# A change to a kernel

A Trainium2 kernel in raw Bass. Each change is traced through the code before it is run; then its result is given, and at the end why.

## The inputs

From the reference program:

~~~python
kernel_name = 'mk_vit_tower_d2_tok_img512_r4_47bc6d'
~~~

The reference program's inputs, by name, type and shape:

~~~text
x: float32 [128, 3, 176, 208]
L0_tok_W: float32 [128, 768]
L0_tok_b: float32 [128]
L0_tok_cls_token: float32 [1, 1, 128]
L0_tok_pos_emb: float32 [1, 144, 1]
L0_attn_ln_w: float32 [128]
L0_attn_ln_b: float32 [128]
L0_attn_in_proj_w: float32 [768, 128]
L0_attn_in_proj_b: float32 [768]
L0_attn_conv_w: float32 [256, 1, 4]
L0_attn_conv_b: float32 [256]
L0_attn_delta_w: float32 [256, 128]
L0_attn_delta_b: float32 [256]
L0_attn_state_mix: float32 [256]
L0_attn_skip_scale: float32 [256]
L0_attn_out_proj_w: float32 [128, 256]
L0_attn_out_proj_b: float32 [128]
L0_ffn_mr_w: float32 [3, 128, 128]
L0_ffn_mr_b: float32 [3, 128]
L0_ffn_mv_w: float32 [3, 128, 128]
L0_ffn_mv_b: float32 [3, 128]
L0_ffn_mv_alpha: float32 [3]
L0_ffn_gate_w: float32 [128, 8]
L0_ffn_gate_b: float32 [8]
L0_ffn_e_w1: float32 [8, 128, 512]
L0_ffn_e_b1: float32 [8, 512]
L0_ffn_e_w2: float32 [8, 512, 128]
L0_ffn_e_b2: float32 [8, 128]
L0_ffn_ln1_g: float32 [128]
L0_ffn_ln1_b: float32 [128]
L0_ffn_ln2_g: float32 [128]
L0_ffn_ln2_b: float32 [128]
L0_ffn_ln3_g: float32 [128]
L0_ffn_ln3_b: float32 [128]
L1_attn_w_qkv: float32 [128, 384]
L1_attn_b_qkv: float32 [384]
L1_attn_w_out: float32 [128, 128]
L1_attn_b_out: float32 [128]
L1_ffn_Wg: float32 [128, 16]
L1_ffn_bg: float32 [16]
L1_ffn_We: float32 [16, 128, 128]
L1_ffn_be: float32 [16, 128]
~~~

## The kernel

This version passes the check below. Parts that the changes do not touch are left out, as marked.

~~~python
from contextlib import ExitStack
import numpy as np
import concourse.bass as bass
from concourse import mybir
F32 = mybir.dt.float32
I32 = mybir.dt.int32
ALU = mybir.AluOpType
ACT = mybir.ActivationFunctionType
AX_X = mybir.AxisListType.X
D = 128
PATCH = 16
CHANNELS = 3
KC = CHANNELS * PATCH * PATCH // 128
GW, GH = 176 // PATCH, 208 // PATCH
NPATCH = GW * GH
S = NPATCH + 1
IMGS = 4
T = IMGS * S
T2 = T // 2
G = 96
NG = T // G
E = 8
FF = 512
FC = FF // 128
BLK = 512
CB = BLK // 128
HEADS = 8
HD = D // HEADS
WIN = 32
QB = 16
NQB = S // QB
KW = 96
KPAD = 224
NWIN = (NQB + 1) // 2
UB = 4
NU = IMGS * NQB // UB
E2 = 16
EPS = 1e-5
NEG = -1e30
COLS = {}
# ... lines 41 to 45 left out
NCOLS = sum(n for _, n in COLS.values())
ROWS = {}
for _name, _n in (("pos", S), ("alpha", 3), ("gate_b", E), ("bg", E2)):
    ROWS[_name] = (sum(n for _, n in ROWS.values()), _n)
NROWS = sum(n for _, n in ROWS.values())
def sizes(images):
    tokens = images * S
    region = -(-tokens // BLK) * BLK + BLK
    blocks = (2 * tokens + E * (BLK - 1)) // BLK
    blocks += blocks % 2
    return tokens, region, blocks
# ... lines 57 to 97 left out
def build(nc, images, a):
    tokens, REGION, NB = sizes(images)
    ITERS = images // (2 * IMGS)
    cw, _ = const_tiles()
    rw, _ = const_rows(images)
    KMAX = rw["kblk"][1]
    assert S % QB == 0 and S % 4 == 0 and T % G == 0 and IMGS * NQB % UB == 0
    with ExitStack() as ctx:
        def sem(name):
            return ctx.enter_context(nc.semaphore(name))
        def sems(name):
            return [sem(f"{name}{s}") for s in range(2)]
        def sb(name, shape, dt=F32, where=ctx):
            return where.enter_context(nc.sbuf_tensor(name, shape, dt))
        expert_in = nc.dram_tensor("expert_in", (E * REGION + BLK, D), F32, kind="Internal").ap()
        expert_out = nc.dram_tensor("expert_out", (NB * BLK, D), F32, kind="Internal").ap()
        h1_dram = nc.dram_tensor("h1_dram", (128, tokens), F32, kind="Internal").ap()
        x2_dram = nc.dram_tensor("x2_dram", (128, tokens), F32, kind="Internal").ap()
        P = [[ctx.enter_context(nc.psum_tensor(f"psum{s}{k}", [128, 2, 512], F32)) for k in range(2)]
             for s in range(2)]
        def pv(s, k):
            return P[s][k][:, :, 0:T2]
        def two(ap):
            return ap.rearrange("p (g n) -> p g n", g=2)
        def four(ap):
            return ap.rearrange("p (m n) -> p m n", m=IMGS)
        def two_two(ap):
            return ap.rearrange("p (g m) n -> p g m n", g=2)
        def pv4(s, k):
            return pv(s, k).rearrange("p g (m n) -> p g m n", m=2)
        cst = sb("cst", [128, sum(n for _, n in cw.values())])
        crow = sb("crow", [128, sum(n for _, n in rw.values())])
        col = sb("col", [128, NCOLS])
        row = sb("row", [128, NROWS])
        def C(name):
            o, n = cw[name]
            return cst[:, o:o + n]
        def R(name):
            o, n = rw[name]
            return crow[:, o:o + n]
        def V(name, k=0):
            o, n = COLS[name]
            return col[:, o + k:o + k + 1]
        def RR(name):
            o, n = ROWS[name]
            return row[:, o:o + n]
        slots = sb("slots", [G, ITERS * 4 * NG])
        weights = sb("weights", [G, ITERS * 4 * NG])
        out_rows = sb("out_rows", [G, ITERS * 4 * NG])
        chosen = sb("chosen", [G, E])
        table = sb("table", [1, 2 * NB], I32)
        tails = sb("tails", [1, E], I32)
        loaded = sem("loaded")
        prep = sem("prep")
        prep_act = sem("prep_act")
        prep_pe = sem("prep_pe")
        consts_ready = sem("consts_ready")
        centered, squared, variance = sems("centered"), sems("squared"), sems("variance")
        logvar, rstd, normed = sems("logvar"), sems("rstd"), sems("normed")
        def ln_pe(pe, s, src, k):
            for g in range(2):
                last = nc.tensor.matmul(P[s][1][:, g, 0:T2], C("center"), two(src)[:, g, :], start=True, stop=True)
            last.then_inc(centered[s], 1)
        def ln_pe_var(pe, s, sq, k):
            pe.wait_ge(squared[s], k + 1)
            for g in range(2):
                last = nc.tensor.matmul(P[s][0][:, g, 0:T2], C("mean"), two(sq)[:, g, :], start=True, stop=True)
            last.then_inc(variance[s], 1)
        def ln_act_square(act, s, sq, k):
            act.wait_ge(centered[s], k + 1)
            nc.scalar.activation(two(sq), pv(s, 1), ACT.Square).then_inc(squared[s], 1)
        def ln_act_rstd(act, s, r, k, kr):
            act.wait_ge(variance[s], k + 1)
            nc.scalar.activation(two(r), pv(s, 0), ACT.Ln, bias=eps_col[:, 0:1]).then_inc(logvar[s], 1)
            act.wait_ge(logvar[s], kr + 1)
            nc.scalar.activation(r, r, ACT.Exp, scale=-0.5).then_inc(rstd[s], 1)
        eps_col = sb("eps_col", [128, 2])
        mem_a = ExitStack()
        w_tok = sb("w_tok", [128, KC, D], F32, mem_a)
        w_in = sb("w_in", [128, 8, 128], F32, mem_a)
        w_out = sb("w_out", [128, 2, D], F32, mem_a)
        w_mr = sb("w_mr", [128, 3, D], F32, mem_a)
        w_mv = sb("w_mv", [128, 3, D], F32, mem_a)
        w_gate = sb("w_gate", [128, E], F32, mem_a)
        in_bias = sb("in_bias", [128, 8], F32, mem_a)
        in_half = sb("in_half", [128, 8], F32, mem_a)
        taps = sb("taps", [128, 8], F32, mem_a)
        conv_b = sb("conv_b", [128, 2], F32, mem_a)
        decay = sb("decay", [128, 2], F32, mem_a)
# ... lines 187 to 190 left out
        def pair(name, shape, dt=F32, where=None):
            return [sb(f"{name}{s}", shape, dt, where or mem_a) for s in range(2)]
# ... lines 193 to 209 left out
        DELTA, DRIVE, PROJ, GATE = (0, 1), (2, 3), (4, 5), (6, 7)
        x_landed, tok_done, embedded = sems("x_landed"), sems("tok_done"), sems("embedded")
        res_done = sems("res_done")
        unit_done, unit_act = sems("unit_done"), sems("unit_act")
        delta_step = sems("delta_step")
        mix_step = sems("mix_step")
        out_done, h1_ready, h1_stored = sems("out_done"), sems("h1_ready"), sems("h1_stored")
        ffn_step, mr_done = sems("ffn_step"), sems("mr_done")
        mv_done, gelu_done = sems("mv_done"), sems("gelu_done")
        x2_stored, logits_done = sems("x2_stored"), sems("logits_done")
        turned, rows_ready, route_step = sems("turned"), sems("rows_ready"), sems("route_step")
        wexp_done, rank_done, slots_ready, scattered = (sems("wexp_done"), sems("rank_done"), sems("slots_ready"),
                                                        sems("scattered"))
        chosen_new = sem("chosen_new")
        LNA = 4
        RSA = LNA + 1
        MIX = 11
        FFN = 11
        x0, x1, view = xn1, xn2, [[unit[s][u] for u in (0, 1, 2)] for s in range(2)]
        pre = rb
        def a_range(i, s):
            return bass.DynSlice((2 * i + s) * T, T)
        def a_sync(sp):
            for dst, src in ((cst, "cst"), (crow, "crow"), (col, "col"), (row, "row"), (w_tok, "w_tok"),
                             (w_in, "w_in"), (w_out, "w_out"), (w_mr, "w_mr"), (w_mv, "w_mv"), (w_gate, "w_gate")):
                src = a[src]
                if src.shape[0] == 1:
                    src = src.to_broadcast([128, src.shape[1]])
                sp.dma_start(dst[:], src).then_inc(loaded, 16)
            with sp.Fori(0, ITERS) as i:
                for s in range(2):
                    sp.wait_ge(tok_done[s], i)
                    sp.dma_start(xin[s][:], a["x"][bass.DynSlice(2 * i + s, 1)].rearrange("o p k n -> (o p) k n")
                                 ).then_inc(x_landed[s], 16)
                for s in range(2):
                    sp.wait_ge(h1_ready[s], i + 1)
                    sp.dma_start(h1_dram[:, a_range(i, s)], h1[s][:]).then_inc(h1_stored[s], 16)
                for s in range(2):
                    sp.wait_ge(ffn_step[s], FFN * i + 11)
                    sp.dma_start(x2_dram[:, a_range(i, s)], x2[s][:]).then_inc(x2_stored[s], 16)
            for s in range(2):
                sp.wait_ge(h1_stored[s], 16 * ITERS)
                sp.wait_ge(x2_stored[s], 16 * ITERS)
        NLOADS = 10
        def a_prep_vector(v):
            n = [0]
            def step(ins):
                n[0] += 1
                ins.then_inc(prep, 1)
            def settle():
                v.wait_ge(prep, n[0])
            step(v.memset(eps_col[:, 0:1], EPS))
            step(v.memset(eps_col[:, 1:2], EPS * EPS))
            step(v.memset(chosen[:], 0.0))
            for s in range(2):
                for c in range(2):
                    step(v.memset(pj[s][c][:], 0.0))
            v.wait_ge(loaded, 16 * NLOADS)
            v.wait_ge(prep_pe, 1)
            step(v.tensor_scalar(w_in[:], w_in[:], V("ln_w"), None, ALU.mult))
            o, _ = COLS["in_b"]
            step(v.tensor_tensor(in_bias[:], P[0][0][:, 0, 0:8], col[:, o:o + 8], ALU.add))
            settle()
            step(v.tensor_scalar(in_half[:], in_bias[:], 0.5, None, ALU.mult))
            for c in range(2):
                o, _ = COLS["conv_w"]
                step(v.tensor_scalar(taps[:, 4 * c:4 * c + 4], col[:, o + 4 * c:o + 4 * c + 4], V("skip", c), None,
                                     ALU.mult))
# ... lines 278 to 307 left out
        def a_prep_scalar(act):
            act.wait_ge(loaded, 16 * NLOADS)
            o, _ = COLS["state_mix"]
            nc.scalar.activation(decay[:], col[:, o:o + 2], ACT.Tanh, scale=0.5).then_inc(prep_act, 1)
            act.wait_ge(consts_ready, 1)
            nc.scalar.activation(alpha[:], alpha[:], ACT.Exp).then_inc(prep_act, 1)
        def a_prep_tensor(pe):
            pe.wait_ge(loaded, 16 * NLOADS)
            for u in range(8):
                last = nc.tensor.matmul(P[0][0][:, 0, u:u + 1], w_in[:, u, :], V("ln_b"), start=True, stop=True)
            last.then_inc(prep_pe, 1)
        def a_tensor(pe):
            a_prep_tensor(pe)
            pe.wait_ge(consts_ready, 2)
            with pe.Fori(0, ITERS) as i:
                for s in range(2):
                    pe.wait_ge(x_landed[s], 16 * i + 16)
                    pe.wait_ge(slots_ready[s], i)
                    for g in range(2):
                        for k in range(KC):
                            last = nc.tensor.matmul(P[s][0][:, g, 0:2 * NPATCH], w_tok[:, k, :],
                                                    xin[s][:, k, g * 2 * NPATCH:(g + 1) * 2 * NPATCH],
                                                    start=(k == 0), stop=(k == KC - 1))
                    last.then_inc(tok_done[s], 1)
                for s in range(2):
                    pe.wait_ge(embedded[s], 2 * i + 2)
# ... lines 334 to 337 left out
                for u in range(8):
                    for s in range(2):
                        if u == 0:
                            pe.wait_ge(normed[s], 2 * i + 2)
                        if u >= 2:
                            pe.wait_ge(unit_act[s], 8 * i + u - 1)
                        for g in range(2):
                            last = nc.tensor.matmul(P[s][u % 2][:, g, 0:T2], w_in[:, u, :], two(xn2[s][:])[:, g, :],
                                                    start=True, stop=True)
                        last.then_inc(unit_done[s], 1)
                for s in range(2):
                    pe.wait_ge(mix_step[s], 2 * MIX * (i + 1))
                    pe.wait_ge(unit_act[s], 8 * i + 8)
                    for g in range(2):
                        for c in range(2):
# ... lines 353 to 355 left out
                for s in range(2):
                    pe.wait_ge(h1_ready[s], i + 1)
                    ln_pe(pe, s, h1[s][:], LNA * i + 1)
                for s in range(2):
                    ln_pe_var(pe, s, sq[s][:], LNA * i + 1)
                for s in range(2):
                    pe.wait_ge(ffn_step[s], FFN * i + 3)
                    for g in range(2):
                        dst = P[s][0][:, g, 0:T2]
# ... lines 365 to 370 left out
                for s in range(2):
                    pe.wait_ge(ffn_step[s], FFN * i + 4)
                    ln_pe(pe, s, pre[s][:], LNA * i + 2)
                for s in range(2):
                    ln_pe_var(pe, s, sq[s][:], LNA * i + 2)
                for k in range(3):
                    for s in range(2):
                        if k == 0:
                            pe.wait_ge(ffn_step[s], FFN * i + 6)
                        if k == 2:
                            pe.wait_ge(gelu_done[s], 3 * i + 1)
# ... lines 382 to 385 left out
                for s in range(2):
                    pe.wait_ge(ffn_step[s], FFN * i + 9)
                    ln_pe(pe, s, pre[s][:], LNA * i + 3)
                for s in range(2):
                    ln_pe_var(pe, s, sq[s][:], LNA * i + 3)
                for s in range(2):
                    pe.wait_ge(ffn_step[s], FFN * i + 11)
                    for g in range(NG):
                        last = nc.tensor.matmul(P[s][0][0:G, 0, g * E:(g + 1) * E], x2[s][:, g * G:(g + 1) * G],
# ... lines 395 to 404 left out
                    nc.tensor.matmul(dst, C("before")[0:G, :], picks[s][:], start=True, stop=False)
# ... lines 406 to 411 left out
        ROUTE = 25
        def a_scalar(act):
# ... lines 414 to 416 left out
            with act.Fori(0, ITERS) as i:
# ... lines 418 to 428 left out
                for u in range(8):
                    for s in range(2):
# ... lines 431 to 435 left out
                        if u in PROJ:
                            ins = nc.scalar.activation(two(zproj[s][u - PROJ[0]][:]), pv(s, u % 2), ACT.Identity,
                                                       bias=in_bias[:, u:u + 1])
                        ins.then_inc(unit_act[s], 1)
                act.preload_act_table_set("natural_log_exp_and_others")
                for n in (1, 2):
# ... lines 442 to 464 left out
        def a_vector(v):
            a_prep_vector(v)
            with v.Fori(0, ITERS) as i:
                for s in range(2):
                    v.wait_ge(tok_done[s], i + 1)
                    for g in range(2):
                        v.tensor_tensor(four(h0[s][:])[:, 2 * g:2 * g + 2, 1:S],
# ... lines 472 to 479 left out
                for c in range(2):
                    for s in range(2):
                        v.wait_ge(unit_act[s], 8 * i + PROJ[c] + 1)
                        v.scalar_tensor_tensor(out=pj[s][c][:, :, 3:], in0=four(unit[s][PROJ[c]][:]), scalar=1.0,
                                               in1=four(zproj[s][c][:]), op0=ALU.add, op1=ALU.mult
# ... lines 485 to 496 left out
                    for s in range(2):
                        v.wait_ge(delta_step[s], 4 * i + 2 * c + 2)
                        for m in range(IMGS):
                            v.tensor_tensor_scan(four(unit[s][DRIVE[c]][:])[:, m, :],
                                                 decay[:, c:c + 1].to_broadcast([128, S]),
                                                 four(unit[s][DELTA[c]][:])[:, m, :], 0.0, ALU.mult, ALU.add
                                                 ).then_inc(mix_step[s], 1)
                    for s in range(2):
# ... lines 505 to 507 left out
                    for s in range(2):
                        v.wait_ge(mix_step[s], MIX * (2 * i + c) + 6 + IMGS)
                        v.wait_ge(unit_act[s], 8 * i + GATE[c] + 1)
                        v.scalar_tensor_tensor(out=acc[s][c][:], in0=unit[s][GATE[c]][:], scalar=1.0,
                                               in1=acc[s][c][:], op0=ALU.add, op1=ALU.mult).then_inc(mix_step[s], 1)
                for s in range(2):
# ... lines 514 to 516 left out
                    v.scalar_tensor_tensor(out=two(h1[s][:]), in0=pv(s, 0), scalar=V("out_b"), in1=two(res[s][:]),
                                           op0=ALU.add, op1=ALU.add).then_inc(h1_ready[s], 1)
                for s in range(2):
                    v.wait_ge(rstd[s], RSA * i + 3)
                    v.tensor_tensor(two(x0[s][:]), pv(s, 1), two(ra[s][:]), ALU.mult).then_inc(ffn_step[s], 1)
                for s in range(2):
                    v.wait_ge(ffn_step[s], FFN * i + 1)
                    p2 = x0[s][:].rearrange("p (n k) -> p n k", k=2)
                    v.tensor_tensor(pool2[s][:], p2[:, :, 0], p2[:, :, 1], ALU.add).then_inc(ffn_step[s], 1)
                for s in range(2):
                    v.wait_ge(ffn_step[s], FFN * i + 2)
                    p4 = pool2[s][:].rearrange("p (n k) -> p n k", k=2)
                    v.tensor_tensor(pool4[s][:], p4[:, :, 0], p4[:, :, 1], ALU.add).then_inc(ffn_step[s], 1)
                for s in range(2):
                    v.wait_ge(mr_done[s], i + 1)
                    v.scalar_tensor_tensor(out=two(pre[s][:]), in0=pv(s, 0), scalar=mr_bias[:, 0:1],
                                           in1=two(x0[s][:]), op0=ALU.add, op1=ALU.add).then_inc(ffn_step[s], 1)
                for s in range(2):
                    v.wait_ge(rstd[s], RSA * i + 4)
                    v.scalar_tensor_tensor(out=two(x1[s][:]), in0=pv(s, 1), scalar=V("ln1_g"), in1=two(ra[s][:]),
                                           op0=ALU.mult, op1=ALU.mult).then_inc(ffn_step[s], 1)
                for s in range(2):
                    v.wait_ge(ffn_step[s], FFN * i + 5)
                    v.tensor_scalar(x1[s][:], x1[s][:], V("ln1_b"), None, ALU.add).then_inc(ffn_step[s], 1)
                for k in range(3):
                    for s in range(2):
                        v.wait_ge(gelu_done[s], 3 * i + k + 1)
                        if k:
                            v.wait_ge(ffn_step[s], FFN * i + 6 + k)
                        v.scalar_tensor_tensor(out=pre[s][:], in0=view[s][k][:], scalar=alpha[:, k:k + 1],
                                               in1=(pre if k else x1)[s][:], op0=ALU.mult, op1=ALU.add
                                               ).then_inc(ffn_step[s], 1)
                for s in range(2):
                    v.wait_ge(rstd[s], RSA * i + 5)
                    v.wait_ge(x2_stored[s], 16 * i)
                    v.scalar_tensor_tensor(out=two(x2[s][:]), in0=pv(s, 1), scalar=V("ln2_g"), in1=two(ra[s][:]),
                                           op0=ALU.mult, op1=ALU.mult).then_inc(ffn_step[s], 1)
                for s in range(2):
                    v.wait_ge(ffn_step[s], FFN * i + 10)
                    v.tensor_scalar(x2[s][:], x2[s][:], V("ln2_b"), None, ALU.add).then_inc(ffn_step[s], 1)
                a_route(v, i)
        def a_route(v, i):
            def over_e(ap):
                return ap.unsqueeze(2).to_broadcast([G, NG, E])
            rev = R("rev")[0:G, :].unsqueeze(1).to_broadcast([G, NG, E])
            done = [[0, 0]]
            def both(make):
                n = done[0][0]
                for s in range(2):
                    if n:
                        v.wait_ge(route_step[s], ROUTE * i + n)
                    make(s).then_inc(route_step[s], 1)
                done[0][0] += 1
# ... lines 570 to 590 left out
            def at(tile, s, choice):
                return tile[:, bass.DynSlice(i * 4 * NG + s * 2 * NG + choice * NG, NG)]
            both(lambda s: v.reciprocal(wsum[s][:], wsum[s][:]))
            both(lambda s: v.tensor_copy(at(weights, s, 0), wsum[s][:]))
            both(lambda s: v.tensor_tensor(at(weights, s, 1), wexp[s][:], wsum[s][:], ALU.mult))
            for s in range(2):
                v.wait_ge(rank_done[s], i + 1)
                v.wait_ge(chosen_new, 2 * i + s)
                v.wait_ge(route_step[s], ROUTE * i + 19)
                v.tensor_tensor(chosen[:], chosen[:], newly[s][:], ALU.add).then_inc(chosen_new, 1)
                v.tensor_tensor(cand[s][:], P[s][0][0:G, 1, 0:NG * E].rearrange("p (g e) -> p g e", e=E),
                                R("first")[0:G, :].unsqueeze(1).to_broadcast([G, NG, E]), ALU.add
                                ).then_inc(route_step[s], 1)
            done[0][0] = 20
            for choice, pick in ((0, pick1), (1, pick2)):
                both(lambda s: v.tensor_tensor(logit[s][:], cand[s][:], pick[s][:], ALU.mult))
                both(lambda s: v.tensor_reduce(slot[s][:, choice * NG:(choice + 1) * NG], logit[s][:], AX_X,
                                               ALU.add))
            both(lambda s: v.tensor_copy(slots[:, bass.DynSlice(i * 4 * NG + s * 2 * NG, 2 * NG)], slot[s][:]))
            assert done[0][0] == ROUTE
            for s in range(2):
                v.wait_ge(scattered[s], 16 * 2 * NG * i)
                v.tensor_copy(slot_i[s][:], slot[s][:]).then_inc(slots_ready[s], 1)
        def a_pool(pool):
            with pool.Fori(0, ITERS) as i:
                for s in range(2):
                    pool.wait_ge(embedded[s], 2 * i + 2)
                    pool.wait_ge(normed[s], 2 * i + 1)
                    pool.tensor_tensor(res[s][:], h0[s][:], xn1[s][:], ALU.add).then_inc(res_done[s], 1)
                for c in range(2):
                    for s in range(2):
                        pool.wait_ge(unit_act[s], 8 * i + DELTA[c] + 1)
                        pool.tensor_scalar(unit[s][DELTA[c]][:], unit[s][DELTA[c]][:], 1.0, 2e-4, ALU.add, ALU.max
                                           ).then_inc(delta_step[s], 1)
                    for s in range(2):
                        pool.wait_ge(unit_act[s], 8 * i + DRIVE[c] + 1)
                        pool.wait_ge(delta_step[s], 4 * i + 2 * c + 1)
                        pool.tensor_tensor(unit[s][DELTA[c]][:], unit[s][DELTA[c]][:], unit[s][DRIVE[c]][:], ALU.mult
                                           ).then_inc(delta_step[s], 1)
                for s in range(2):
                    pool.wait_ge(rows_ready[s], 2 * i + 2)
                    pool.wait_ge(slots_ready[s], i + 1)
                    for choice in range(2):
                        for g in range(NG):
                            n = choice * NG + g
                            pool.indirect_dma_start(
                                out=expert_in[:, :],
                                out_offset=bass.IndirectOffsetOnAxis(ap=slot_i[s][:, n:n + 1], axis=0),
                                in_=rows[s][:, g, :], in_offset=None).then_inc(scattered[s], 16)
            for s in range(2):
                pool.wait_ge(scattered[s], 16 * 2 * NG * ITERS)
        mem_a.close()
        mem_b = ExitStack()
        WCOLS = FF + FC * D + FC + 1
        w_blk = pair("w_blk", [128, WCOLS], F32, mem_b)
        rows_in, rows_out = pair("rows_in", [128, CB, D], F32, mem_b), pair("rows_out", [128, CB, D], F32, mem_b)
        x_t, y_t = pair("x_t", [128, BLK], F32, mem_b), pair("y_t", [128, BLK], F32, mem_b)
        hid = pair("hid", [128, FC, BLK], F32, mem_b)
        zeros = sb("zeros", [128, CB * D], F32, mem_b)
        count = sb("count", [128, E], F32, mem_b)
        nblk, ends, ones_e = (sb("nblk", [128, E], F32, mem_b), sb("ends", [128, E], F32, mem_b),
                              sb("ones_e", [128, E], F32, mem_b))
        over = sb("over", [128, E, KMAX], F32, mem_b)
        past = sb("past", [1, NB, E], F32, mem_b)
        blk_e, blk_done = sb("blk_e", [1, NB], F32, mem_b), sb("blk_done", [1, NB], F32, mem_b)
        shift = sb("shift", [128, E], F32, mem_b)
        moved = sb("moved", [G, ITERS * 4 * NG], F32, mem_b)
        count_done, table_step, table_ready = sem("count_done"), sem("table_step"), sem("table_ready")
        out_rows_step, zero_filled = sem("out_rows_step"), sem("zero_filled")
        w_landed, r_landed, block_stored = sems("w_landed"), sems("r_landed"), sems("block_stored")
        in_turned, xt_ready, hid_done, hid_ready = (sems("in_turned"), sems("xt_ready"), sems("hid_done"),
                                                    sems("hid_ready"))
        y_done, yt_ready, out_turned, rows_out_ready = (sems("y_done"), sems("yt_ready"), sems("out_turned"),
                                                        sems("rows_out_ready"))
        TB = [P[s][0][:, 0, :] for s in range(2)]
        HB = [[P[s][0][:, 1, :], P[s][1][:, 0, :]] for s in range(2)]
        YB = [P[s][1][:, 1, :] for s in range(2)]
        def b_sync(sp):
            sp.wait_ge(table_ready, 1)
            for s in range(2):
                sp.wait_ge(scattered[s], 16 * 2 * NG * ITERS)
            for e in range(E + 1):
                if e < E:
                    n = sp.value_load(tails[0:1, e:e + 1], min_val=0, max_val=tokens)
                    at = bass.DynSlice(n + e * REGION, BLK)
                else:
                    at = slice(E * REGION, E * REGION + BLK)
                sp.dma_start(expert_in[at, :].rearrange("(p c) d -> p (c d)", c=CB), zeros[:]
                             ).then_inc(zero_filled, 16)
            sp.wait_ge(zero_filled, 16 * (E + 1))
            def load(n, s, k, first):
                if not first:
                    sp.wait_ge(yt_ready[s], k)
                e = sp.value_load(table[0:1, bass.DynSlice(NB + n, 1)], min_val=0, max_val=E - 1)
                sp.dma_start(w_blk[s][:], a["w_exp"][bass.DynSlice(e * 128, 128), :]).then_inc(w_landed[s], 16)
                r = sp.value_load(table[0:1, bass.DynSlice(n, 1)], min_val=0, max_val=E * REGION)
                sp.dma_start(rows_in[s][:].rearrange("p c d -> p (c d)"),
                             expert_in[bass.DynSlice(r, BLK), :].rearrange("(p c) d -> p (c d)", c=CB)
                             ).then_inc(r_landed[s], 16)
            def store(n, s, k):
                sp.wait_ge(rows_out_ready[s], k + 1)
                sp.dma_start(expert_out[bass.DynSlice(n * BLK, BLK), :].rearrange("(p c) d -> p (c d)", c=CB),
                             rows_out[s][:].rearrange("p c d -> p (c d)")).then_inc(block_stored[s], 16)
            for s in range(2):
                load(s, s, 0, True)
            with sp.Fori(1, NB // 2) as i:
                for s in range(2):
                    load(2 * i + s, s, i, False)
                    store(2 * i + s - 2, s, i - 1)
            for s in range(2):
                store(NB - 2 + s, s, NB // 2 - 1)
            for s in range(2):
                sp.wait_ge(block_stored[s], 16 * (NB // 2))
        def b_tensor(pe):
            pe.wait_ge(chosen_new, 2 * ITERS)
            for s in range(2):
                pe.wait_ge(rows_ready[s], 2 * ITERS)
                pe.wait_ge(slots_ready[s], ITERS)
            nc.tensor.matmul(YB[0][:, 0:E], C("ones")[0:G, :], chosen[:], start=True, stop=True).then_inc(count_done, 1)
            def turn_in(s, k):
                pe.wait_ge(r_landed[s], 16 * k + 16)
                for c in range(CB):
                    last = nc.tensor.transpose(TB[s][:, c * 128:(c + 1) * 128], rows_in[s][:, c, :], C("ident"))
                last.then_inc(in_turned[s], 1)
            def hidden(s, k, c):
                if c == 0:
                    pe.wait_ge(w_landed[s], 16 * k + 16)
                    pe.wait_ge(xt_ready[s], k + 1)
                if c >= 2:
                    pe.wait_ge(hid_ready[s], FC * k + c - 1)
                nc.tensor.matmul(HB[s][c % 2], w_blk[s][:, c * 128:(c + 1) * 128], x_t[s][:], start=True, stop=True
                                 ).then_inc(hid_done[s], 1)
            def outputs(s, k):
                for c in range(FC):
                    pe.wait_ge(hid_ready[s], FC * k + c + 1)
                    last = nc.tensor.matmul(YB[s], w_blk[s][:, FF + c * D:FF + (c + 1) * D], hid[s][:, c, :],
                                            start=(c == 0), stop=(c == FC - 1))
                last.then_inc(y_done[s], 1)
            def turn_out(s, k):
                pe.wait_ge(yt_ready[s], k + 1)
                for c in range(CB):
                    last = nc.tensor.transpose(TB[s][:, c * 128:(c + 1) * 128], y_t[s][:, c * 128:(c + 1) * 128],
                                               C("ident"))
                last.then_inc(out_turned[s], 1)
            def block(s, k, first=False, final=False):
                hidden(s, k, 0)
                hidden(s, k, 1)
                if not first:
                    turn_out(1 - s, k - 1 + s)
                hidden(s, k, 2)
                hidden(s, k, 3)
                if not final:
                    if not first:
                        pe.wait_ge(rows_out_ready[1 - s], k + s)
                    turn_in(1 - s, k + s)
                outputs(s, k)
# ... lines 747 to 756 left out
        def b_scalar(act):
            act.preload_act_table(ACT.Gelu_apprx_tanh)
            with act.Fori(0, NB // 2) as i:
                for s in range(2):
                    for c in range(FC):
                        act.wait_ge(hid_done[s], FC * i + c + 1)
                        if c == 0:
                            act.wait_ge(y_done[s], i)
                        nc.scalar.activation(hid[s][:, c, :], HB[s][c % 2], ACT.Gelu_apprx_tanh,
                                             bias=w_blk[s][:, FF + FC * D + c:FF + FC * D + c + 1]
                                             ).then_inc(hid_ready[s], 1)
        def b_vector(v):
            n = [0]
            def chain(ins):
                n[0] += 1
                ins.then_inc(table_step, 1)
                v.wait_ge(table_step, n[0])
# ... lines 774 to 803 left out
            def take_in(s, k):
                v.wait_ge(in_turned[s], k + 1)
                v.tensor_copy(x_t[s][:], TB[s]).then_inc(xt_ready[s], 1)
            def block(s, k, first=False, final=False):
                if not first:
                    v.wait_ge(out_turned[1 - s], k + s)
                    v.wait_ge(block_stored[1 - s], 16 * (k - 1 + s))
                    v.tensor_copy(rows_out[1 - s][:].rearrange("p c d -> p (c d)"), TB[1 - s]
                                  ).then_inc(rows_out_ready[1 - s], 1)
                if not final:
                    take_in(1 - s, k + s)
                v.wait_ge(y_done[s], k + 1)
                v.tensor_scalar(y_t[s][:], YB[s], w_blk[s][:, WCOLS - 1:WCOLS], None, ALU.add
                                ).then_inc(yt_ready[s], 1)
            take_in(0, 0)
            block(0, 0, first=True)
# ... lines 820 to 826 left out
            v.wait_ge(block_stored[1], 16 * (NB // 2 - 1))
            v.tensor_copy(rows_out[1][:].rearrange("p c d -> p (c d)"), TB[1]).then_inc(rows_out_ready[1], 1)
        mem_b.close()
        mem_c = ExitStack()
        def pair_c(name, shape, dt=F32):
            return pair(name, shape, dt, mem_c)
# ... lines 833 to 851 left out
        l16, c16, p16 = (pair_c("l16", [1, IMGS, E2]), pair_c("c16", [1, IMGS, E2]), pair_c("p16", [1, IMGS, E2]))
        m16, b16, g16 = pair_c("m16", [1, IMGS]), pair_c("b16", [1, IMGS]), pair_c("g16", [1, IMGS])
        pick_i = pair_c("pick_i", [1, IMGS], I32)
        gate_bc = pair_c("gate_bc", [128, IMGS])
        wsel = pair_c("wsel", [128, IMGS, D + 1])
        outs = pair_c("outs", [128, T])
        loaded_c, c_ready = sem("loaded_c"), sem("c_ready")
        h_landed, choice_step, gathered = sems("h_landed"), sems("choice_step"), sems("gathered")
        moe_done, trunk_step = sems("moe_done"), sems("trunk_step")
        qk_done, qk_ready = sems("qk_done"), sems("qk_ready")
        val_done, val_ready, qdiag_ready = sems("val_done"), sems("val_ready"), sems("qdiag_ready")
        scores_done, soft_step, ex_ready = sems("scores_done"), sems("soft_step"), sems("ex_ready")
        ext_done, ext_ready, pv_done, own_ready = sems("ext_done"), sems("ext_ready"), sems("pv_done"), sems("own_ready")
        heads_done, att_ready, proj_done = sems("heads_done"), sems("att_ready"), sems("proj_done")
        tail_step, router_pe, pick_step, pick_exp = (sems("tail_step"), sems("router_pe"), sems("pick_step"),
                                                     sems("pick_exp"))
        gate_ready, wsel_landed = sems("gate_ready"), sems("wsel_landed")
        last_done, out_step, out_stored = sems("last_done"), sems("out_step"), sems("out_stored")
        LNC = 3
        LN0 = LNA * ITERS
        RS0 = RSA * ITERS
        TRUNK = 4
        TAIL = 4
        SOFT = 6
        def c_sync(sp):
            for dst, src in ((w_qkv, "w_qkv"), (w_att, "w_att"), (w_g, "w_g")):
                sp.dma_start(dst[:], a[src]).then_inc(loaded_c, 16)
            with sp.Fori(0, ITERS) as i:
                for s in range(2):
                    sp.wait_ge(trunk_step[s], TRUNK * i)
                    sp.dma_start(h1c[s][:], h1_dram[:, a_range(i, s)]).then_inc(h_landed[s], 16)
                    sp.dma_start(x2c[s][:], x2_dram[:, a_range(i, s)]).then_inc(h_landed[s], 16)
                for s in range(2):
                    sp.wait_ge(pick_step[s], PICK * (i + 1))
                    sp.wait_ge(out_step[s], (IMGS + 1) * i)
                    for m in range(IMGS):
                        e = sp.value_load(pick_i[s][0:1, m:m + 1], min_val=0, max_val=E2 - 1)
                        sp.dma_start(wsel[s][:, m, :], a["w_last"][bass.DynSlice(e * 128, 128), :]
                                     ).then_inc(wsel_landed[s], 16)
                for s in range(2):
                    sp.wait_ge(out_step[s], (IMGS + 1) * (i + 1))
                    sp.dma_start(a["out"][:, a_range(i, s)], outs[s][:]).then_inc(out_stored[s], 16)
            for s in range(2):
                sp.wait_ge(out_stored[s], 16 * ITERS)
        def c_pool(pool):
            for s in range(2):
                pool.wait_ge(block_stored[s], 16 * (NB // 2))
            with pool.Fori(0, ITERS) as i:
                for s in range(2):
                    pool.wait_ge(choice_step[s], 2 * i + 1)
                    pool.wait_ge(moe_done[s], i)
                    for n in range(2 * NG):
                        pool.indirect_dma_start(
                            out=ycho[s][:, n, :], out_offset=None, in_=expert_out[:, :],
                            in_offset=bass.IndirectOffsetOnAxis(ap=place[s][:, n:n + 1], axis=0)
                        ).then_inc(gathered[s], 16)
                for u in range(NU):
                    for s in range(2):
                        if u == 0:
                            pool.wait_ge(qk_ready[s], 2 * i + 1)
                        if u >= 2:
                            pool.wait_ge(scores_done[s], NU * i + u - 1)
                        pool.tensor_tensor(
                            qdiag[s][u % 2][:],
                            qs[s][:, u * UB * QB:(u + 1) * UB * QB].rearrange("p (b q) -> p b q", b=UB).unsqueeze(2)
                            .to_broadcast([128, UB, HEADS, QB]),
                            C("head_rows").unsqueeze(1).unsqueeze(3).to_broadcast([128, UB, HEADS, QB]),
                            ALU.mult).then_inc(qdiag_ready[s], 1)
        def c_tensor(pe):
            pe.wait_ge(c_ready, 1)
            for s in range(2):
                pe.wait_ge(rows_out_ready[s], NB // 2)
            with pe.Fori(0, ITERS) as i:
                for s in range(2):
                    pe.wait_ge(gathered[s], 16 * 2 * NG * (i + 1))
                    pe.wait_ge(choice_step[s], 2 * i + 2)
                    pe.wait_ge(gate_ready[s], i)
                    for g in range(NG):
                        dst = P[s][0][:, g // 3, (g % 3) * G:(g % 3 + 1) * G]
                        for choice in range(2):
                            n = choice * NG + g
                            last = nc.tensor.matmul(dst, ycho[s][:, n, :], wdiag[s][:, n, :],
                                                    start=(choice == 0), stop=(choice == 1))
                    last.then_inc(moe_done[s], 1)
                for s in range(2):
                    pe.wait_ge(trunk_step[s], TRUNK * i + 1)
                    pe.wait_ge(out_step[s], (IMGS + 1) * i)
                    ln_pe(pe, s, prec[s][:], LN0 + LNC * i)
                for s in range(2):
                    ln_pe_var(pe, s, sqc[s][:], LN0 + LNC * i)
                for s in range(2):
                    pe.wait_ge(trunk_step[s], TRUNK * i + 3)
                    ln_pe(pe, s, h2[s][:], LN0 + LNC * i + 1)
                for s in range(2):
                    ln_pe_var(pe, s, sqc[s][:], LN0 + LNC * i + 1)
                for k in range(2):
                    for s in range(2):
                        if k == 0:
                            pe.wait_ge(trunk_step[s], TRUNK * i + 4)
                        for g in range(2):
                            last = nc.tensor.matmul(
# ... lines 953 to 1032 left out
                for s in range(2):
                    pe.wait_ge(pick_step[s], PICK * (i + 1))
                    nc.tensor.matmul(P[s][0][:, 0, 128:128 + IMGS], C("ones")[0:1, :], g16[s][:],
                                     start=True, stop=True).then_inc(router_pe[s], 1)
# ... lines 1037 to 1042 left out
        PICK = 12
        def c_scalar(act):
            act.preload_act_table_set("natural_log_exp_and_others")
            act.wait_ge(c_ready, 1)
            with act.Fori(0, ITERS) as i:
# ... lines 1048 to 1081 left out
                for s in range(2):
                    act.wait_ge(pick_step[s], PICK * i + 9)
                    nc.scalar.activation(p16[s][:], l16[s][:], ACT.Exp).then_inc(pick_exp[s], 1)
        def c_vector(v):
# ... lines 1086 to 1092 left out
            with v.Fori(0, ITERS) as i:
# ... lines 1094 to 1097 left out
                for s in range(2):
                    w = weights[:, bass.DynSlice(i * 4 * NG + s * 2 * NG, 2 * NG)]
                    v.wait_ge(moe_done[s], i)
                    v.tensor_tensor(wdiag[s][:], C("ident")[0:G, 0:G].unsqueeze(1).to_broadcast([G, 2 * NG, G]),
                                    w.unsqueeze(2).to_broadcast([G, 2 * NG, G]), ALU.mult).then_inc(choice_step[s], 1)
                for s in range(2):
                    v.wait_ge(moe_done[s], i + 1)
                    v.wait_ge(h_landed[s], 32 * i + 32)
                    v.tensor_tensor(two(prec[s][:]), pv(s, 0), two(x2c[s][:]), ALU.add).then_inc(trunk_step[s], 1)
                for s in range(2):
                    v.wait_ge(rstd[s], RS0 + LNC * i + 1)
                    v.scalar_tensor_tensor(out=two(xm[s][:]), in0=pv(s, 1), scalar=V("ln3_g"), in1=two(rc[s][:]),
                                           op0=ALU.mult, op1=ALU.mult).then_inc(trunk_step[s], 1)
                for s in range(2):
                    v.wait_ge(trunk_step[s], TRUNK * i + 2)
                    v.scalar_tensor_tensor(out=h2[s][:], in0=xm[s][:], scalar=V("ln3_b"), in1=h1c[s][:],
                                           op0=ALU.add, op1=ALU.add).then_inc(trunk_step[s], 1)
                for s in range(2):
                    v.wait_ge(rstd[s], RS0 + LNC * i + 2)
                    v.tensor_tensor(two_two(xpad[s][:])[:, :, :, WIN:WIN + S], pv4(s, 1),
                                    two(rc[s][:]).rearrange("p g (m n) -> p g m n", m=2), ALU.mult
                                    ).then_inc(trunk_step[s], 1)
                for u in range(NU):
                    k = NU * i + u
# ... lines 1122 to 1171 left out
                for s in range(2):
# ... lines 1173 to 1175 left out
                    for m in range(IMGS):
                        v.tensor_scalar(four(outs[s][:])[:, m, :], P[s][1][:, m // 2, (m % 2) * S:(m % 2 + 1) * S],
                                        wsel[s][:, m, D:D + 1], gate_bc[s][:, m:m + 1], ALU.add, ALU.mult
                                        ).then_inc(out_step[s], 1)
                for s in range(2):
                    v.wait_ge(out_step[s], (IMGS + 1) * i + IMGS)
                    v.tensor_tensor(outs[s][:], outs[s][:], h3[s][:], ALU.add).then_inc(out_step[s], 1)
        def c_pick(v, i):
            done = [0]
            def over(ap):
                return ap.unsqueeze(2).to_broadcast([1, IMGS, E2])
            def both(make):
                for s in range(2):
                    if done[0]:
                        v.wait_ge(pick_step[s], PICK * i + done[0])
                    make(s).then_inc(pick_step[s], 1)
                done[0] += 1
            for s in range(2):
# ... lines 1194 to 1213 left out
            both(lambda s: v.tensor_copy(g16[s][:], b16[s][:]))
            assert done[0] == PICK
        mem_c.close()
        block = ctx.enter_context(nc.Block())
        @block.sync
        def _(sp):
            a_sync(sp)
            b_sync(sp)
            c_sync(sp)
        @block.gpsimd
        def _(pool):
            a_pool(pool)
            c_pool(pool)
        @block.scalar
        def _(act):
            a_scalar(act)
            b_scalar(act)
            c_scalar(act)
        @block.vector
        def _(v):
            a_vector(v)
            b_vector(v)
            c_vector(v)
        @block.tensor
        def _(pe):
            a_tensor(pe)
            b_tensor(pe)
            c_tensor(pe)
def kernel(**inputs):
# ... lines 1243 to 1247 left out
    def chunks(w, n):
        return w.reshape(n, 128)
# ... lines 1250 to 1288 left out
    a = {k: nc.dram_tensor(f"{k}_in", v.shape, mybir.dt.from_np(v.dtype), kind="ExternalInput").ap()
         for k, v in arrays.items()}
    a["out"] = nc.dram_tensor("out", (128, images * S), F32, kind="ExternalOutput").ap()
# ... lines 1292 to 1296 left out
~~~

## The check

Each version is built for the chip and then run in the instruction-level simulator with its race detector on. The run must end, and the outputs must be finite and agree with the reference within bounds. A version can fail by a data race, a semaphore race, a deadlock, NaN or inf, wrong values, a read of memory that it has not written, or a refusal by the build. The simulator fills memory that was never written with NaN and refuses most reads of bytes that still belong to an earlier tile. The race detector takes semaphore waits and drains, with what follows from them, as order. Queue order serves between TensorE's matmuls and transposes, except in the row-tile case below; on another engine it does not order a compute instruction's write after an earlier compute instruction's read, whatever the distance. It also counts as data races, when nothing orders them, two engines on one PSUM bank and 32-partition quadrant, reads included; two matmuls from different row tiles of one tiling mode into one bank and quadrant; and two Pool instructions in which different Q7 cores both read or both write the same 16 partitions, the cores being counted from each operand's start partition. A wait on an engine's compute instruction covers its earlier compute instructions. Most reads of SBUF or PSUM bytes last written under another tensor's name are refused, padding included.

## Change 1, to the kernel above

~~~diff
--- before.py
+++ after.py
@@ -154,6 +154,9 @@
         consts_ready = sem("consts_ready")
         centered, squared, variance = sems("centered"), sems("squared"), sems("variance")
         logvar, rstd, normed = sems("logvar"), sems("rstd"), sems("normed")
+        def hold(eng, s, value):
+            eng.wait_ge(s, value)
+            eng.wait_ge(loaded, 16)
         def ln_pe(pe, s, src, k):
             for g in range(2):
                 last = nc.tensor.matmul(P[s][1][:, g, 0:T2], C("center"), two(src)[:, g, :], start=True, stop=True)
@@ -238,14 +241,14 @@
                 sp.dma_start(dst[:], src).then_inc(loaded, 16)
             with sp.Fori(0, ITERS) as i:
                 for s in range(2):
-                    sp.wait_ge(tok_done[s], i)
+                    hold(sp, tok_done[s], i)
                     sp.dma_start(xin[s][:], a["x"][bass.DynSlice(2 * i + s, 1)].rearrange("o p k n -> (o p) k n")
                                  ).then_inc(x_landed[s], 16)
                 for s in range(2):
-                    sp.wait_ge(h1_ready[s], i + 1)
+                    hold(sp, h1_ready[s], i + 1)
                     sp.dma_start(h1_dram[:, a_range(i, s)], h1[s][:]).then_inc(h1_stored[s], 16)
                 for s in range(2):
-                    sp.wait_ge(ffn_step[s], FFN * i + 11)
+                    hold(sp, ffn_step[s], FFN * i + 11)
                     sp.dma_start(x2_dram[:, a_range(i, s)], x2[s][:]).then_inc(x2_stored[s], 16)
             for s in range(2):
                 sp.wait_ge(h1_stored[s], 16 * ITERS)
@@ -619,7 +622,7 @@
                     pool.tensor_tensor(res[s][:], h0[s][:], xn1[s][:], ALU.add).then_inc(res_done[s], 1)
                 for c in range(2):
                     for s in range(2):
-                        pool.wait_ge(unit_act[s], 8 * i + DELTA[c] + 1)
+                        hold(pool, unit_act[s], 8 * i + DELTA[c] + 1)
                         pool.tensor_scalar(unit[s][DELTA[c]][:], unit[s][DELTA[c]][:], 1.0, 2e-4, ALU.add, ALU.max
                                            ).then_inc(delta_step[s], 1)
                     for s in range(2):
@@ -629,7 +632,7 @@
                                            ).then_inc(delta_step[s], 1)
                 for s in range(2):
                     pool.wait_ge(rows_ready[s], 2 * i + 2)
-                    pool.wait_ge(slots_ready[s], i + 1)
+                    hold(pool, slots_ready[s], i + 1)
                     for choice in range(2):
                         for g in range(NG):
                             n = choice * NG + g
@@ -680,7 +683,7 @@
             sp.wait_ge(zero_filled, 16 * (E + 1))
             def load(n, s, k, first):
                 if not first:
-                    sp.wait_ge(yt_ready[s], k)
+                    hold(sp, yt_ready[s], k)
                 e = sp.value_load(table[0:1, bass.DynSlice(NB + n, 1)], min_val=0, max_val=E - 1)
                 sp.dma_start(w_blk[s][:], a["w_exp"][bass.DynSlice(e * 128, 128), :]).then_inc(w_landed[s], 16)
                 r = sp.value_load(table[0:1, bass.DynSlice(n, 1)], min_val=0, max_val=E * REGION)
@@ -688,7 +691,7 @@
                              expert_in[bass.DynSlice(r, BLK), :].rearrange("(p c) d -> p (c d)", c=CB)
                              ).then_inc(r_landed[s], 16)
             def store(n, s, k):
-                sp.wait_ge(rows_out_ready[s], k + 1)
+                hold(sp, rows_out_ready[s], k + 1)
                 sp.dma_start(expert_out[bass.DynSlice(n * BLK, BLK), :].rearrange("(p c) d -> p (c d)", c=CB),
                              rows_out[s][:].rearrange("p c d -> p (c d)")).then_inc(block_stored[s], 16)
             for s in range(2):
@@ -878,18 +881,18 @@
                 sp.dma_start(dst[:], a[src]).then_inc(loaded_c, 16)
             with sp.Fori(0, ITERS) as i:
                 for s in range(2):
-                    sp.wait_ge(trunk_step[s], TRUNK * i)
+                    hold(sp, trunk_step[s], TRUNK * i)
                     sp.dma_start(h1c[s][:], h1_dram[:, a_range(i, s)]).then_inc(h_landed[s], 16)
                     sp.dma_start(x2c[s][:], x2_dram[:, a_range(i, s)]).then_inc(h_landed[s], 16)
                 for s in range(2):
-                    sp.wait_ge(pick_step[s], PICK * (i + 1))
-                    sp.wait_ge(out_step[s], (IMGS + 1) * i)
+                    hold(sp, pick_step[s], PICK * (i + 1))
+                    hold(sp, out_step[s], (IMGS + 1) * i)
                     for m in range(IMGS):
                         e = sp.value_load(pick_i[s][0:1, m:m + 1], min_val=0, max_val=E2 - 1)
                         sp.dma_start(wsel[s][:, m, :], a["w_last"][bass.DynSlice(e * 128, 128), :]
                                      ).then_inc(wsel_landed[s], 16)
                 for s in range(2):
-                    sp.wait_ge(out_step[s], (IMGS + 1) * (i + 1))
+                    hold(sp, out_step[s], (IMGS + 1) * (i + 1))
                     sp.dma_start(a["out"][:, a_range(i, s)], outs[s][:]).then_inc(out_stored[s], 16)
             for s in range(2):
                 sp.wait_ge(out_stored[s], 16 * ITERS)
@@ -899,7 +902,7 @@
             with pool.Fori(0, ITERS) as i:
                 for s in range(2):
                     pool.wait_ge(choice_step[s], 2 * i + 1)
-                    pool.wait_ge(moe_done[s], i)
+                    hold(pool, moe_done[s], i)
                     for n in range(2 * NG):
                         pool.indirect_dma_start(
                             out=ycho[s][:, n, :], out_offset=None, in_=expert_out[:, :],
~~~

### Trace

**Step 1. The diff, hunk by hunk.**
- Helper `hold(eng, s, value)`: emits `eng.wait_ge(s, value)` and then `eng.wait_ge(loaded, 16)`. Semaphore `loaded`.
- `a_sync`: three waits become `hold` (`tok_done[s]`, `h1_ready[s]`, `ffn_step[s]`), in front of the DMAs on `xin`, `h1`, `x2`.
- `a_pool`: the `unit_act[s]` wait before the DELTA `tensor_scalar`.
- `a_pool`: the `slots_ready[s]` wait before the scatter.
- `b_sync.load`: the `yt_ready[s]` wait.
- `b_sync.store`: the `rows_out_ready[s]` wait.
- `c_sync`: `trunk_step`, `pick_step`, `out_step` (twice).
- `c_pool`: the `moe_done[s]` wait before the gather.

No buffer, bank, shape or index changes. No wait is removed.

**Step 2. Is the helper well formed where it is used?**
`loaded = sem("loaded")` is bound before `hold` in the same `build`, so the closure finds it. The parameter `s` is the semaphore and each call passes an element such as `tok_done[s]`. The values are the old expressions (`i`, `FFN * i + 11`, `k + 1`), forwarded unchanged to the same `wait_ge`. The second wait takes the constant 16. Every original wait therefore survives with its threshold.

**Step 3. Who increments `loaded`, and when?**
In `a_sync` the loop over `cst, crow, col, row, w_tok, w_in, w_out, w_mr, w_mv, w_gate` issues ten DMAs, each `sp.dma_start(dst[:], src).then_inc(loaded, 16)`. Ten names agree with `NLOADS = 10`. No wait stands between them, so all ten can be in flight at once, and the final value is 160. No other increment and no clear of `loaded` is printed.

The existing waits are `v.wait_ge(loaded, 16 * NLOADS)`, `act.wait_ge(loaded, 16 * NLOADS)` and `pe.wait_ge(loaded, 16 * NLOADS)`. They ask for 160, which only the completion of all ten can give.

**Step 4. Can the new waits hang?**
`loaded` climbs to 160 from DMAs that wait for nothing, since SP issues them first, and it stays there. A threshold of 16 is passed on every engine. On SP the wait follows the ten issues on the same sequencer, so it blocks no increment it needs. There is no cycle here.

**Step 5. The first `hold` on SP, by hand.**
At `i = 0`, `s = 0`, SP has just issued the tenth load. It then runs `hold(sp, tok_done[0], 0)`. The first wait is `tok_done[0] >= 0`, true at once, and it orders nothing. The second is `loaded >= 16`, with up to ten unfinished DMAs able to increment `loaded`.

Which increments meet it? The value 16 may come wholly from the `cst` load, wholly from the `row` load if that small one lands earlier, or from parts of several.

Question: does the issue order on SP fix which one? The Trainium skill's page "DMA: Bandwidth & Descriptors" says completion is not FIFO per issuing engine. A later DMA that uses one engine can reach its full count while an earlier one on sixteen is unfinished. It also says that two in-flight DMAs sharing one semaphore can fill an intermediate threshold from each other's early completions. Issue order therefore does not settle the question.

So this wait sits at a partial threshold, 16 of 160, over ten mutually unordered increments. That is the check's description of a wait that different increments can meet.

**Step 6. Does any earlier line on SP order the ten loads before this wait?**
Between the last `then_inc(loaded, 16)` and the first `hold` stand only `with sp.Fori(0, ITERS) as i:` and `for s in range(2):`. In the unchanged code SP went straight to the `xin` load and never waited on `loaded`. The 160-waits are on Vector, Scalar and Tensor, and nothing from them reaches SP before this point, because `tok_done[0] >= 0` needs no signal. The exposure is present on the first trip whatever `ITERS` is.

The next call, `hold(sp, tok_done[1], 0)`, has the same state: 16 is already known to be reached, but the remaining nine loads are still unordered.

**Step 7. Does memory suffer from it?**
After the wait SP loads `xin[0]`, which is not among the ten destinations. Readers of `cst`, `w_tok` and the rest on Vector, Scalar and Tensor keep their 160-waits. A loose 16 thus lets no new access go early: neither values nor buffer contents change, and no data race follows from this hunk. The fault is confined to the semaphore.

**Step 8. Later `hold` calls on SP.**
`hold(sp, h1_ready[s], i + 1)` at `i = 0` needs `h1_ready >= 1`. That Vector instruction comes after `v.wait_ge(loaded, 16 * NLOADS)` in `a_prep_vector`, so what that wait showed is ordered before it. All ten increments are therefore ordered before the second wait, whose value is already 160. The `ffn_step`, `yt_ready`, `rows_out_ready`, `trunk_step`, `pick_step` and `out_step` calls come later on the same queue, so they are settled by that point.

**Step 9. The Pool calls.**
First trip: `hold(pool, unit_act[s], 8 * 0 + DELTA[0] + 1)` waits for `unit_act >= 1`. This comes from Scalar, whose stream begins with `a_prep_scalar`'s 160-wait if the left-out opening of `a_scalar` calls it; that line is not printed. Independently, Pool has already passed `normed[s] >= 1` and `embedded[s] >= 2`, whose increments are in left-out lines. The embedding matmul behind `tok_done` follows `pe.wait_ge(loaded, 16 * NLOADS)`. The printed Tensor line for unit 0, behind `unit_done`, also follows that wait. The scatter and `moe_done` calls come later still, so no further exposure shows on Pool.

**Step 10. Neighbours of the added waits.**
Each one stands directly after the wait it accompanies and before the same DMA or Pool instruction. An extra wait removes no order, so slot reuse of `xin`, `unit`, `w_blk`, `rows_out`, `h1c`, `wsel` and `outs` stays as before. No operand or space changes.

**Step 11. Weighing.**
The only fault found is the first `hold` on SP: `loaded >= 16` while ten unordered DMAs share that semaphore. It is reached on every schedule, and no printed line orders the ten before it. Hang, data race and wrong values are closed by steps 4, 7 and 10. The forecast is a semaphore race, reported at the first wait in `a_sync`. The remaining doubt is whether the detector tolerates a partial wait that guards nothing.

Verdict before the run: it fails with a semaphore race (chance of passing: 10 in 100).

### Result

The version failed with a semaphore race.

~~~text
SemaphoreRace: SP (I-3827) waits for semaphore $100 loaded >= 16, which can be met by SP (I-52) (incremented it to 16) and also by SP (I-61) (incremented it to 160): on hardware the wait may pass after either.
~~~

## Trying a fix

Step 5 found it: SP's `loaded >= 16` can be met by I-52, which took `loaded` to 16, or by I-61, which took it to 160. The shared line in `hold` must ask for all ten loads, `16 * NLOADS`, which mends every call at once.

~~~diff
--- before.py
+++ after.py
@@ -157,5 +157,5 @@
         def hold(eng, s, value):
             eng.wait_ge(s, value)
-            eng.wait_ge(loaded, 16)
+            eng.wait_ge(loaded, 16 * NLOADS)
         def ln_pe(pe, s, src, k):
             for g in range(2):
~~~

The value 160 is reached only when all ten loads have completed, so no smaller set of increments can meet the wait. SP issues all ten before its first `hold`, and they wait for nothing, so no hang follows. `NLOADS` is assigned in `build` before the block bodies call `hold`, so the closure resolves. The added waits remove no order. What remains is a small risk of a second fault that the first one hid. Chance of passing: 95 in 100.

The patched version passed the check.

The pass confirms that a threshold of 160 in `hold` removes the semaphore race and brings no hang; the version was not run on a chip. This is a cure: the wait now names one state, all ten loads complete. It gives up the overlap of the first trip's `xin` loads with those ten loads. "must ask for all ten loads" is too strong: one wait for 160 on SP before its loop would also order them there. The printed code shows no other place to mend.

## Why change 1 failed

The deciding rule is that, among DMAs in flight on one semaphore, an increment which a wait does not count is safe only if it is ordered after the wait, or after the increments that the wait counted. None of the ten loads is so ordered. Before the change SP never waited on `loaded`, and the printed waits on Vector, Scalar and Tensor asked for the full sum.

On a chip the loose wait would harm nothing: it guards no access of its own, every old wait keeps its threshold, and the printed preparation code on Vector, Scalar and Tensor still waits for 160. Chip behaviour: not run.

The trace in hindsight. The forecast was right as to the kind of fault. The message gives the SP wait only by its number; that it is one of the first trip's `xin` calls follows from steps 5, 6 and 8. Step 5 decided it, with step 6, which found no line that closes the gap; step 3's count of ten loads and 160 holds.

Two sentences need correction. Step 5 credits the check with a description of a wait that different increments can meet; the check as printed only names the semaphore race, and the description comes with the message. Step 6 speaks of the remaining nine loads; by step 5 the 16 may come from parts of several, so none of the ten is known to be complete.

Step 9 rested partly on left-out lines: the opening of `a_scalar` and the increments of `embedded` and `normed`. The message names only an SP wait, and the patched version, whose Pool calls wait for 160, leaves that point without consequence.

The result settles step 11's open doubt: the detector does not tolerate a partial wait that guards nothing. The pass of the patched version agrees with step 4, that the helper brings no hang.

To carry over. When a change adds a wait on a semaphore that several in-flight DMAs share, compare its threshold with the sum of all increments that can be outstanding there: a partial value names no particular DMA. It is a semaphore race, even if the wait protects nothing, where an increment that it does not count is ordered neither after the wait nor after the increments that it counted.
